# A change to a kernel

A Trainium2 kernel in raw Bass. Each change is traced through the code before it is run; then its result is given, and at the end why.

## The inputs

The reference program's inputs, by name, type and shape:

~~~text
x: float32 [16, 128, 128]
ctx_1024: float32 [16, 128, 128]
L0_xattn_igate_w: float32 [8, 384]
L0_xattn_igate_b: float32 [8]
L0_xattn_fgate_w: float32 [8, 384]
L0_xattn_fgate_b: float32 [8]
L0_xattn_ln_scale: float32 [128]
L0_ffn_k0: bool [256, 512]
L0_ffn_k1: bool [512, 512]
L0_ffn_k2: bool [512, 128]
L0_ffn_s0: float32 []
L0_ffn_s1: float32 []
L0_ffn_s2: float32 []
~~~

## The kernel

This version passes the check below.

~~~python
from contextlib import ExitStack
import concourse.bass as bass
from concourse import mybir
F32 = mybir.dt.float32
F16 = mybir.dt.float16
U8 = mybir.dt.uint8
ALU = mybir.AluOpType
ACT = mybir.ActivationFunctionType
B, S, D = 16, 128, 128
NH = 8
DH = D // NH
GB = 4
NG = B // GB
FFN_LAG = GB + 3
SLOTS = B + FFN_LAG + 1
FB = 3
F = 512
FT = F // 128
VW = 32
ONE = DH
TOK = GB * S
LN_EPS = 1e-5
EPS = 1e-6
LOWEST = -3.0e38
NEVER = 1e30
QK_SCALE = 1.0 / DH ** 0.5
X2_SCALE = 2.0 ** 12
W0_SCALE = 2.0 ** -4
W1_SCALE = 2.0 ** -9
OUT_SCALE = 8.0 / (X2_SCALE * W0_SCALE * W1_SCALE)
def ffn_of_slot(n):
    f, r = divmod(n - FFN_LAG, GB)
    early, late = (([(f - 1, 8)], [(f, 0), (f, 1)]), ([(f, 2), (f, 3)], [(f, 4)]),
                   ([(f, 5)], [(f, 6)]), ([(f, 7)], []))[r]
    return tuple([(i, m) for i, m in part if 0 <= i < NG] for part in (early, late))
def xattn_ffn(nc, x, ctx_in, igate_w, igate_b, fgate_w, fgate_b, ln_scale, k0, k1, k2, s0, s1, s2, running_max, out):
    with ExitStack() as stack:
        def sb(name, shape, dt=F32):
            return stack.enter_context(nc.sbuf_tensor(name, shape, dt))
        def ps(name, shape, dt=F32):
            return stack.enter_context(nc.psum_tensor(name, shape, dt))
        def sem(name):
            return stack.enter_context(nc.semaphore(name))
        ident = sb("ident", [128, 128])
        ident16 = sb("ident16", [128, 128], F16)
        gate_rows = sb("gate_rows", [2 * NH, 3 * D])
        wq = sb("wq", [128, 2, VW])
        wkv = sb("wkv", [128, 2, VW])
        bias_in = sb("bias_in", [NH, 2])
        gate_b = sb("gate_b", [128, 2])
        lns = sb("lns", [128, D])
        minus_half = sb("minus_half", [128, 1])
        s_in = sb("s_in", [128, 3])
        s_work = sb("s_work", [128, 8])
        k0_in = sb("k0_in", [128, 2, F], U8)
        k1_in = sb("k1_in", [128, FT, F], U8)
        k2_in = sb("k2_in", [128, FT, D], U8)
        w0 = sb("w0", [128, F], F16)
        w1 = sb("w1", [128, FT, F], F16)
        w2 = sb("w2", [128, FT, D], F16)
        xs = sb("xs", [128, B, D])
        cs_in = sb("cs_in", [128, B, D])
        vals = sb("vals", [128, 2, GB, NH, VW])
        xn = sb("xn", [128, 2 * GB, D])
        st_q = sb("st_q", [128, GB, 6])
        mv_q = sb("mv_q", [128, GB, 2])
        ve_q = sb("ve_q", [128, GB])
        rs_q = sb("rs_q", [128, GB])
        qcT = sb("qcT", [128, 2, GB, 2, S])
        q_heads = sb("q_heads", [128, 2, GB, NH, S])
        f_min = sb("f_min", [128, S])
        f_abs = sb("f_abs", [128, S])
        f_exp = sb("f_exp", [128, S])
        f_ln = sb("f_ln", [128, S])
        cumf = sb("cumf", [128, S])
        a_row = sb("a_row", [128, S])
        max_row = sb("max_row", [128, 2, S])
        m_row = sb("m_row", [128, S])
        aT = sb("aT", [128, 2, GB, VW])
        em = sb("em", [128, 2, GB, VW])
        maxb = sb("maxb", [128, 2, GB, NH, S])
        dmat = sb("dmat", [128, 2, NH, S])
        cmat = sb("cmat", [128, 2, NH, S])
        oT = sb("oT", [128, 2, 2, S])
        den = sb("den", [128, 2, NH])
        hatt = sb("hatt", [128, 2, D])
        st_h = sb("st_h", [128, 2, 6])
        mv_h = sb("mv_h", [128, 2, 2])
        ve_h = sb("ve_h", [128, 2])
        rs_h = sb("rs_h", [128, 2])
        hsc = sb("hsc", [128, 2, D])
        x1 = sb("x1", [128, 3, GB, D])
        st_x = sb("st_x", [128, 2, 6])
        mv_x = sb("mv_x", [128, 2, 2])
        ve_x = sb("ve_x", [128, 2])
        rs_x = sb("rs_x", [128, 2])
        x2 = sb("x2", [128, 2, D])
        x2p = sb("x2p", [128, 2, 2, D], F16)
        x2T = sb("x2T", [128, 2, TOK], F16)
        h1 = sb("h1", [128, FT, 2, TOK], F16)
        h2 = sb("h2", [128, FT, 2, TOK], F16)
        outb = sb("outb", [128, 2, GB, D])
        pG = ps("pG", [128, 4, S])
        pS = ps("pS", [128, NH, S])
        pO = ps("pO", [128, 4, S])
        pX = ps("pX", [128, 2, TOK], F16)
        pF = [ps(f"pF{i}", [128, TOK], F32) for i in range(FB)]
        ctx_loaded = [sem(f"ctx_loaded{g}") for g in range(NG)]
        x_loaded = [sem(f"x_loaded{g}") for g in range(NG)]
        gatew_loaded = sem("gatew_loaded")
        ffnw_loaded = sem("ffnw_loaded")
        lns_loaded = sem("lns_loaded")
        consts_ready = sem("consts_ready")
        q_heads_cleared = sem("q_heads_cleared")
        cleared = sem("cleared")
        gatew_turned = sem("gatew_turned")
        gatew_ready = sem("gatew_ready")
        ffnw_ready = sem("ffnw_ready")
        q_stats = sem("q_stats")
        q_rstd = sem("q_rstd")
        xn_ready = sem("xn_ready")
        vals_ready = sem("vals_ready")
        turned = sem("turned")
        turned_out = sem("turned_out")
        gates_ready = sem("gates_ready")
        f_min_ready = sem("f_min_ready")
        f_ln_ready = sem("f_ln_ready")
        max_ready = sem("max_ready")
        m_ready = sem("m_ready")
        am_turned = sem("am_turned")
        am_ready = sem("am_ready")
        max_stored = sem("max_stored")
        max_spread = [[sem(f"max_spread{p}{j}") for j in range(GB)] for p in range(2)]
        heads_spread = [sem(f"heads_spread{p}") for p in range(2)]
        scores_ready = sem("scores_ready")
        exp_ready = sem("exp_ready")
        masked = sem("masked")
        c_ready = sem("c_ready")
        pv_ready = sem("pv_ready")
        oT_ready = sem("oT_ready")
        o_turned = sem("o_turned")
        o_read = sem("o_read")
        h_stats = sem("h_stats")
        h_centre = sem("h_centre")
        h_rstd = sem("h_rstd")
        x_stats = sem("x_stats")
        x_rstd = sem("x_rstd")
        x1_ready = sem("x1_ready")
        x2_ready = sem("x2_ready")
        x2_high = sem("x2_high")
        x2_low = sem("x2_low")
        x2_turned = sem("x2_turned")
        x2T_ready = sem("x2T_ready")
        ffn_sums = sem("ffn_sums")
        ffn_high = sem("ffn_high")
        ffn_low = sem("ffn_low")
        out_ready = sem("out_ready")
        out_stored = [sem(f"out_stored{p}") for p in range(2)]
        dve_own = sem("dve_own")
        act_own = sem("act_own")
        pool_own = sem("pool_own")
        def group_rows(dram, g):
            return dram[GB * g:GB * (g + 1)].rearrange("b s d -> s b d")
        def store(sp, g):
            sp.wait_ge(out_ready, g + 1)
            sp.dma_start(group_rows(out, g), outb[:, g % 2]).then_inc(out_stored[g % 2], 16)
        block = stack.enter_context(nc.Block())
        @block.sync
        def _(sp):
            def load_x(g):
                sp.dma_start(xs[:, GB * g:GB * (g + 1)], group_rows(x, g)).then_inc(x_loaded[g], 16)
            def load_ctx(g):
                sp.dma_start(cs_in[:, GB * g:GB * (g + 1)], group_rows(ctx_in, g)).then_inc(ctx_loaded[g], 16)
            load_x(0)
            for n, bias in enumerate((igate_b, fgate_b)):
                sp.dma_start(bias_in[:, n:n + 1], bias.rearrange("(h a) -> h a", a=1)).then_inc(gatew_loaded, 16)
            load_x(1)
            load_ctx(1)
            for k_dram, k_in in ((k0, k0_in), (k1, k1_in), (k2, k2_in)):
                sp.dma_start(k_in[:, :, :], k_dram.rearrange("(c p) n -> p c n", p=128)).then_inc(ffnw_loaded, 16)
            load_x(2)
            def spread_heads(g):
                sp.wait_ge(q_heads_cleared, g % 2 + 1)
                if g >= 2:
                    sp.wait_ge(scores_ready, 2 * GB * (g - 1))
                sp.wait_ge(turned_out, GB // 2 * (g + 1))
                for h in range(NH):
                    sp.dma_start(q_heads[DH * h:DH * (h + 1), g % 2, :, h],
                                  qcT[DH * h:DH * (h + 1), g % 2, :, 0]).then_inc(heads_spread[g % 2], 16)
            for g in range(NG):
                spread_heads(g)
                p = g % 2
                sp.wait_ge(max_ready, g + 1)
                sp.dma_start(running_max[g], max_row[:, p, :]).then_inc(max_stored, 16)
                sp.wait_ge(max_stored, 16 * (g + 1))
                if g >= 2:
                    sp.wait_ge(exp_ready, GB * (g - 1))
                for j in range(GB):
                    sp.dma_start(maxb[:, p, j],
                                 running_max[g:g + 1, 32 * j:32 * j + NH].broadcast_to([128, NH, S])).then_inc(max_spread[p][j], 16)
                if g == 0:
                    load_ctx(2)
                    load_x(3)
                    load_ctx(3)
            for g in range(NG):
                store(sp, g)
            for p in range(2):
                sp.wait_ge(out_stored[p], 16 * (NG // 2))
        @block.tensor
        def _(pe):
            def turn(pair):
                n = 2 * pair
                g = n // GB
                if n % GB == 0:
                    pe.wait_ge(ctx_loaded[g], 16)
                pe.wait_ge(xn_ready, n + 2)
                if pair == 0:
                    pe.wait_ge(gatew_ready, 1)
                elif pair % 2 == 0:
                    pe.wait_ge(am_ready, g)
                else:
                    pe.wait_ge(turned_out, pair)
                for i in range(2):
                    pe.transpose(pG[:, 2 * i], xn[:, (n + i) % (2 * GB)], ident[:, :])
                    last = pe.transpose(pG[:, 2 * i + 1], cs_in[:, n + i], ident[:, :])
                last.then_inc(turned, 1)
            def gates(g):
                pe.wait_ge(turned_out, GB // 2 * (g + 1))
                for n in range(2):
                    for part, w in enumerate((wq, wkv)):
                        for j in range(GB):
                            last = pe.matmul(pG[32 * j:32 * j + VW, n], w[:, n, :], qcT[:, g % 2, j, part],
                                             start=(part == 0), stop=(part == 1))
                last.then_inc(gates_ready, 1)
            def turn_am(g):
                pe.wait_ge(m_ready, g + 1)
                pe.transpose(pG[:, 2], a_row[:, :], ident[:, :])
                pe.transpose(pG[:, 3], m_row[:, :], ident[:, :]).then_inc(am_turned, 1)
            def scores(n):
                g, j = divmod(n, GB)
                if j == 0:
                    pe.wait_ge(heads_spread[g % 2], 16 * NH * (g // 2 + 1))
                for half in range(2):
                    if n >= 1:
                        pe.wait_ge(c_ready, 2 * (n - 1) + half + 1)
                    pe.matmul(pS[:, 4 * half:4 * half + 4].rearrange("p h s -> p (h s)"), qcT[:, g % 2, j, 1],
                              q_heads[:, g % 2, j, 4 * half:4 * half + 4].rearrange("p h s -> p (h s)"),
                              start=True, stop=True).then_inc(scores_ready, 1)
            def weigh(n):
                pe.wait_ge(vals_ready, n + 1)
                if n >= 1:
                    pe.wait_ge(o_read, n)
                for half in range(2):
                    pe.wait_ge(c_ready, 2 * n + half + 1)
                    for i in range(4):
                        h = 4 * half + i
                        last = pe.matmul(pO[32 * i:32 * i + VW, half], vals[:, n // GB % 2, n % GB, h],
                                         cmat[:, n % 2, h], start=True, stop=True)
                last.then_inc(pv_ready, 1)
            def turn_o(n):
                pe.wait_ge(oT_ready, n + 1)
                for half in range(2):
                    last = pe.transpose(pO[:, 2 + half], oT[:, n % 2, half], ident[:, :])
                last.then_inc(o_turned, 1)
            def turn_x2(n):
                g, j = divmod(n, GB)
                if j == 0 and g >= 1:
                    pe.wait_ge(x2T_ready, g)
                pe.wait_ge(x2_high, n + 1)
                pe.wait_ge(x2_low, n + 1)
                for part in range(2):
                    last = pe.transpose(pX[:, part, S * j:S * (j + 1)], x2p[:, n % 2, part], ident16[:, :])
                last.then_inc(x2_turned, 1)
            def ffn(f, m):
                if m == 2 * FT:
                    pe.wait_ge(ffn_low, 2 * FT * (f + 1))
                elif m >= FB:
                    pe.wait_ge(ffn_low, 2 * FT * f + m - FB + 1)
                elif f >= 1 and m == FB - 1:
                    pe.wait_ge(out_ready, f)
                elif f >= 1:
                    pe.wait_ge(ffn_low, 2 * FT * f + m - FB + 2)
                bank = pF[m % FB][:, :]
                if m < FT:
                    if m == 0:
                        pe.wait_ge(ffnw_ready, 1)
                        pe.wait_ge(x2T_ready, f + 1)
                    for part in range(2):
                        last = pe.matmul(bank, w0[:, 128 * m:128 * (m + 1)], x2T[:, part],
                                         start=(part == 0), stop=(part == 1))
                elif m < 2 * FT:
                    for k in range(FT):
                        pe.wait_ge(ffn_low, 2 * FT * f + k + 1)
                        for part in range(2):
                            last = pe.matmul(bank, w1[:, k, 128 * (m - FT):128 * (m - FT + 1)], h1[:, k, part],
                                             start=(k == 0 and part == 0), stop=(k == FT - 1 and part == 1))
                else:
                    for j in range(GB):
                        for k in range(FT):
                            for part in range(2):
                                last = pe.matmul(bank[:, D * j:D * (j + 1)], h2[:, k, part, S * j:S * (j + 1)],
                                                 w2[:, k], start=(k == 0 and part == 0),
                                                 stop=(k == FT - 1 and part == 1))
                last.then_inc(ffn_sums, 1)
            pe.wait_ge(consts_ready, 1)
            pe.wait_ge(gatew_loaded, 16 * 4)
            for part in range(3):
                last = pe.transpose(pG[:, part, 0:2 * NH], gate_rows[:, D * part:D * (part + 1)],
                                    ident[0:2 * NH, 0:2 * NH])
            for j in range(GB):
                last = pe.matmul(pG[32 * j:32 * j + VW, 3, 0:2], ident[0:NH, 0:VW], bias_in[:, :], start=True, stop=True)
            last.then_inc(gatew_turned, 1)
            turn(0)
            turn(1)
            gates(0)
            turn_am(0)
            turn(2)
            turn(3)
            for n in range(SLOTS):
                g, k = divmod(n, GB)
                prepare = n < B and g + 1 < NG
                early, late = ffn_of_slot(n)
                if prepare and k == 0:
                    gates(g + 1)
                if n < B:
                    scores(n)
                if prepare and k == 1:
                    turn_am(g + 1)
                if 0 <= n - 1 < B:
                    weigh(n - 1)
                if 0 <= n - 4 < B:
                    turn_x2(n - 4)
                if k == 3 and g + 2 < NG:
                    turn(2 * (g + 2))
                for f, m in early[:1]:
                    ffn(f, m)
                if 0 <= n - 1 < B:
                    turn_o(n - 1)
                if k == 3 and g + 2 < NG:
                    turn(2 * (g + 2) + 1)
                for f, m in early[1:] + late:
                    ffn(f, m)
        @block.scalar
        def _(act):
            own = [0]
            def step(ins):
                own[0] += 1
                ins.then_inc(act_own, 1)
                act.wait_ge(act_own, own[0])
            def turn_out(pair):
                g, j = divmod(2 * pair, GB)
                act.wait_ge(turned, pair + 1)
                if j == 0 and g >= 2:
                    act.wait_ge(scores_ready, 2 * GB * (g - 1))
                act.copy(qcT[:, g % 2, j:j + 2].rearrange("p j a s -> p (j a) s"), pG[:, :]).then_inc(turned_out, 1)
            def gate_logs(g):
                act.wait_ge(f_min_ready, g + 1)
                step(act.activation(f_abs[:, :], pG[:, 1], ACT.Abs, bias=gate_b[:, 1:2]))
                step(act.activation(f_exp[:, :], f_abs[:, :], ACT.Exp, scale=-1.0))
                act.activation(f_ln[:, :], f_exp[:, :], ACT.Ln, bias=1.0).then_inc(f_ln_ready, 1)
            def gate_out(g):
                act.wait_ge(am_turned, g + 1)
                if g >= 2:
                    act.wait_ge(o_read, GB * (g - 1))
                act.copy(aT[:, g % 2].rearrange("p j h -> p (j h)"), pG[:, 2])
                e = em[:, g % 2].rearrange("p j h -> p (j h)")
                step(act.activation(e, pG[:, 3], ACT.Exp, scale=-1.0))
                act.activation(e, e, ACT.Copy, bias=EPS).then_inc(am_ready, 1)
            def decay(n, heads):
                if n >= B:
                    return
                g, j = divmod(n, GB)
                if heads[0] == 0:
                    act.wait_ge(am_ready, g + 1)
                    act.wait_ge(masked, n + 1)
                    if n >= 2:
                        act.wait_ge(c_ready, 2 * (n - 1))
                for h in heads:
                    last = act.activation(dmat[:, n % 2, h], maxb[:, g % 2, j, h], ACT.Exp,
                                          bias=aT[:, g % 2, j, h:h + 1], scale=-1.0)
                if heads[-1] == NH - 1:
                    last.then_inc(exp_ready, 1)
            def take_o(n):
                act.wait_ge(pv_ready, n + 1)
                if n >= 2:
                    act.wait_ge(o_turned, n - 1)
                act.copy(oT[:, n % 2], pO[:, 0:2]).then_inc(oT_ready, 1)
            def x2_take_high(n):
                act.wait_ge(x2_ready, n + 1)
                if n >= 2:
                    act.wait_ge(x2_turned, n - 1)
                act.copy(x2p[:, n % 2, 0], x2[:, n % 2]).then_inc(x2_high, 1)
            def high(f, m):
                if m == 2 * FT:
                    return
                act.wait_ge(ffn_sums, (2 * FT + 1) * f + m + 1)
                dst = h1 if m < FT else h2
                if m == 0 and f >= 1:
                    act.wait_ge(ffn_sums, (2 * FT + 1) * f)
                act.activation(dst[:, m % FT, 0], pF[m % FB][:, :], ACT.Relu).then_inc(ffn_high, 1)
            act.preload_act_table_set("natural_log_exp_and_others")
            act.dma_start(cs_in[:, 0:GB], group_rows(ctx_in, 0)).then_inc(ctx_loaded[0], 16)
            act.dma_start(gate_rows[0:NH, :], igate_w).then_inc(gatew_loaded, 16)
            act.dma_start(gate_rows[NH:2 * NH, :], fgate_w).then_inc(gatew_loaded, 16)
            act.dma_start(lns[:, :], ln_scale.rearrange("(a d) -> a d", a=1).broadcast_to([128, D])).then_inc(lns_loaded, 16)
            for i, s in enumerate((s0, s1, s2)):
                act.dma_start(s_in[:, i:i + 1], s.rearrange("(a d) -> a d", a=1).broadcast_to([128, 1])).then_inc(ffnw_loaded, 16)
            act.wait_ge(consts_ready, 1)
            turn_out(0)
            turn_out(1)
            gate_logs(0)
            gate_out(0)
            turn_out(2)
            turn_out(3)
            decay(0, range(NH))
            for n in range(SLOTS):
                g, k = divmod(n, GB)
                prepare = n < B and g + 1 < NG
                for f, m in ffn_of_slot(n - 1)[1]:
                    high(f, m)
                if prepare and k == 0:
                    gate_logs(g + 1)
                if prepare and k == 1:
                    gate_out(g + 1)
                decay(n + 1, range(0, 3))
                if 0 <= n - 1 < B:
                    take_o(n - 1)
                if k == 3 and g + 2 < NG:
                    turn_out(2 * (g + 2))
                if 0 <= n - 3 < B:
                    x2_take_high(n - 3)
                decay(n + 1, range(3, 6))
                for f, m in ffn_of_slot(n)[0]:
                    high(f, m)
                if k == 3 and g + 2 < NG:
                    turn_out(2 * (g + 2) + 1)
                decay(n + 1, range(6, NH))
        @block.vector
        def _(dve):
            own = [0]
            def mark(ins):
                own[0] += 1
                ins.then_inc(dve_own, 1)
                return own[0]
            def step(ins):
                dve.wait_ge(dve_own, mark(ins))
            def q_statistics(n):
                if n >= B:
                    return None
                if n % GB == 0:
                    dve.wait_ge(x_loaded[n // GB], 16)
                return mark(dve.bn_stats(st_q[:, n % GB], xs[:, n]))
            def q_moments(n, stats):
                if n >= B:
                    return
                dve.wait_ge(dve_own, stats)
                if n >= GB:
                    dve.wait_ge(q_rstd, n - GB + 1)
                dve.bn_aggr(mv_q[:, n % GB], st_q[:, n % GB]).then_inc(q_stats, 1)
            def norm_q(n):
                if n >= B:
                    return
                dve.wait_ge(q_rstd, n + 1)
                dve.wait_ge(q_stats, n + 1)
                if n >= 2 * GB and n % 2 == 0:
                    dve.wait_ge(turned, (n - 2 * GB) // 2 + 1)
                dve.tensor_scalar(xn[:, n % (2 * GB)], xs[:, n], mv_q[:, n % GB, 0:1], rs_q[:, n % GB:n % GB + 1],
                                  ALU.subtract, ALU.mult).then_inc(xn_ready, 1)
            def forget_min(g):
                dve.wait_ge(gates_ready, g + 1)
                dve.tensor_scalar(f_min[:, :], pG[:, 1], gate_b[:, 1:2], 0.0, ALU.add, ALU.min).then_inc(f_min_ready, 1)
            def gate_scans(g):
                dve.wait_ge(f_ln_ready, g + 1)
                dve.wait_ge(f_min_ready, g + 1)
                step(dve.tensor_tensor_scan(cumf[:, :], f_min[:, :], f_ln[:, :], 0.0, ALU.add, ALU.subtract))
                if g >= 1:
                    dve.wait_ge(am_turned, g)
                step(dve.scalar_tensor_tensor(out=a_row[:, :], in0=pG[:, 0], scalar=gate_b[:, 0:1], in1=cumf[:, :],
                                              op0=ALU.add, op1=ALU.subtract))
                if g >= 2:
                    dve.wait_ge(max_stored, 16 * (g - 1))
                dve.tensor_tensor_scan(max_row[:, g % 2], a_row[:, :], a_row[:, :], LOWEST,
                                       ALU.max, ALU.max).then_inc(max_ready, 1)
                dve.wait_ge(max_ready, g + 1)
                dve.tensor_tensor(m_row[:, :], cumf[:, :], max_row[:, g % 2], ALU.add).then_inc(m_ready, 1)
            def make_c(n):
                dve.wait_ge(exp_ready, n + 1)
                if n >= 2:
                    dve.wait_ge(pv_ready, n - 1)
                for half in range(2):
                    part = slice(4 * half, 4 * half + 4)
                    dve.wait_ge(scores_ready, 2 * n + half + 1)
                    dve.scalar_tensor_tensor(out=cmat[:, n % 2, part].rearrange("p h s -> p (h s)"),
                                             in0=pS[:, part].rearrange("p h s -> p (h s)"), scalar=QK_SCALE,
                                             in1=dmat[:, n % 2, part].rearrange("p h s -> p (h s)"),
                                             op0=ALU.mult, op1=ALU.mult).then_inc(c_ready, 1)
            def by_head(n):
                return pO[:, 2:4].rearrange("p a (i v) -> p (a i) v", v=VW)
            def normalizer_1(n):
                dve.wait_ge(o_turned, n + 1)
                dve.wait_ge(am_ready, n // GB + 1)
                return mark(dve.scalar_tensor_tensor(out=den[:, n % 2], in0=by_head(n)[:, :, ONE], scalar=EPS,
                                                     in1=em[:, n // GB % 2, n % GB, 0:NH],
                                                     op0=ALU.subtract, op1=ALU.max, reverse0=True))
            def normalizer_2(n, before):
                dve.wait_ge(dve_own, before)
                return mark(dve.scalar_tensor_tensor(out=den[:, n % 2], in0=by_head(n)[:, :, ONE], scalar=EPS,
                                                     in1=den[:, n % 2], op0=ALU.add, op1=ALU.max))
            def normalizer_3(n, before):
                dve.wait_ge(dve_own, before)
                return mark(dve.reciprocal(den[:, n % 2], den[:, n % 2]))
            def head_out(n, before):
                dve.wait_ge(dve_own, before)
                dve.tensor_tensor(hatt[:, n % 2].rearrange("p (h d) -> p h d", d=DH), by_head(n)[:, :, 0:DH],
                                  den[:, n % 2].unsqueeze(2).broadcast_to([128, NH, DH]), ALU.mult).then_inc(o_read, 1)
            def h_statistics(n):
                dve.wait_ge(o_read, n + 1)
                return mark(dve.bn_stats(st_h[:, n % 2], hatt[:, n % 2]))
            def h_moments(n, before):
                dve.wait_ge(dve_own, before)
                dve.bn_aggr(mv_h[:, n % 2], st_h[:, n % 2]).then_inc(h_stats, 1)
            def h_centred(n):
                if n == 0:
                    dve.wait_ge(lns_loaded, 16)
                dve.wait_ge(h_stats, n + 1)
                dve.scalar_tensor_tensor(out=hsc[:, n % 2], in0=hatt[:, n % 2], scalar=mv_h[:, n % 2, 0:1],
                                         in1=lns[:, :], op0=ALU.subtract, op1=ALU.mult).then_inc(h_centre, 1)
            def residual(n):
                g, j = divmod(n, GB)
                if j == 0 and g >= 3:
                    dve.wait_ge(out_ready, g - 2)
                dve.wait_ge(h_centre, n + 1)
                dve.wait_ge(h_rstd, n + 1)
                dve.scalar_tensor_tensor(out=x1[:, g % 3, j], in0=hsc[:, n % 2], scalar=rs_h[:, n % 2:n % 2 + 1],
                                         in1=xs[:, n], op0=ALU.mult, op1=ALU.add).then_inc(x1_ready, 1)
            def x_statistics(n):
                dve.wait_ge(x1_ready, n + 1)
                return mark(dve.bn_stats(st_x[:, n % 2], x1[:, n // GB % 3, n % GB]))
            def x_moments(n, before):
                dve.wait_ge(dve_own, before)
                dve.bn_aggr(mv_x[:, n % 2], st_x[:, n % 2]).then_inc(x_stats, 1)
            def norm_x(n):
                e = n % 2
                dve.wait_ge(x_rstd, n + 1)
                dve.wait_ge(x_stats, n + 1)
                if n >= 2:
                    dve.wait_ge(x2_low, n - 1)
                dve.tensor_scalar(x2[:, e], x1[:, n // GB % 3, n % GB], mv_x[:, e, 0:1], rs_x[:, e:e + 1],
                                  ALU.subtract, ALU.mult).then_inc(x2_ready, 1)
            def take_x2T(g):
                dve.wait_ge(x2_turned, GB * (g + 1))
                if g >= 1:
                    dve.wait_ge(ffn_sums, (2 * FT + 1) * (g - 1) + FT)
                dve.tensor_copy(x2T[:, :, :], pX[:, :, :]).then_inc(x2T_ready, 1)
            def low(f, m):
                if m == 2 * FT:
                    dve.wait_ge(ffn_sums, (2 * FT + 1) * (f + 1))
                    if f >= 2:
                        dve.wait_ge(out_stored[f % 2], 16 * (f // 2))
                    dve.scalar_tensor_tensor(out=outb[:, f % 2].rearrange("p j d -> p (j d)"), in0=pF[m % FB][:, :],
                                             scalar=s_work[:, 7:8], in1=x1[:, f % 3].rearrange("p j d -> p (j d)"),
                                             op0=ALU.mult, op1=ALU.add).then_inc(out_ready, 1)
                    return
                dve.wait_ge(ffn_high, 2 * FT * f + m + 1)
                dst = h1 if m < FT else h2
                dve.scalar_tensor_tensor(out=dst[:, m % FT, 1], in0=pF[m % FB][:, :], scalar=0.0, in1=dst[:, m % FT, 0],
                                         op0=ALU.max, op1=ALU.subtract).then_inc(ffn_low, 1)
            def ffn_weights():
                dve.wait_ge(ffnw_loaded, 16 * 6)
                step(dve.tensor_scalar(s_work[:, 0:2], s_in[:, 0:2], 0.0, 2.0, ALU.is_ge, ALU.mult))
                step(dve.tensor_scalar(s_work[:, 0:2], s_work[:, 0:2], 1.0, None, ALU.subtract))
                step(dve.tensor_tensor(s_work[:, 2:4], s_work[:, 0:2], s_in[:, 0:2], ALU.mult))
                step(dve.tensor_scalar(s_work[:, 4:5], s_work[:, 0:1], W0_SCALE, None, ALU.mult))
                step(dve.tensor_scalar(s_work[:, 5:6], s_work[:, 1:2], 2.0 * W1_SCALE, None, ALU.mult))
                step(dve.tensor_scalar(s_work[:, 6:7], s_work[:, 1:2], W1_SCALE, None, ALU.mult))
                step(dve.tensor_tensor(s_work[:, 7:8], s_work[:, 2:3], s_work[:, 3:4], ALU.mult))
                step(dve.tensor_tensor(s_work[:, 7:8], s_work[:, 7:8], s_in[:, 2:3], ALU.mult))
                step(dve.tensor_scalar(s_work[:, 7:8], s_work[:, 7:8], OUT_SCALE, None, ALU.mult))
                step(dve.tensor_tensor(w0[:, :], k0_in[:, 0], k0_in[:, 1], ALU.subtract))
                step(dve.tensor_scalar(w0[:, :], w0[:, :], s_work[:, 4:5], None, ALU.mult))
                step(dve.tensor_scalar(w1[:, :, :], k1_in[:, :, :], s_work[:, 5:6], s_work[:, 6:7],
                                       ALU.mult, ALU.subtract))
                dve.tensor_scalar(w2[:, :, :], k2_in[:, :, :], 2.0, 1.0, ALU.mult, ALU.subtract).then_inc(ffnw_ready, 1)
            def gate_cols(part):
                return pG[:, part, 0:2 * NH].rearrange("p (n h) -> p n h", n=2)
            step(dve.memset(wq[:, :, :], 0.0))
            dve.memset(wkv[:, :, :], 0.0).then_inc(cleared, 1)
            dve.wait_ge(cleared, 1)
            def q_group(g):
                at = q_statistics(GB * g)
                for n in range(GB * g, GB * (g + 1)):
                    after = q_statistics(n + 1) if n + 1 < GB * (g + 1) else None
                    q_moments(n, at)
                    at = after
            def norm_group(g):
                for n in range(GB * g, GB * (g + 1)):
                    norm_q(n)
            q_group(0)
            dve.wait_ge(gatew_turned, 1)
            step(dve.tensor_copy(gate_b[:, :], pG[:, 3, 0:2]))
            step(dve.tensor_copy(wq[:, :, 0:NH], gate_cols(0)))
            step(dve.tensor_copy(wkv[:, :, 0:NH], gate_cols(1)))
            dve.tensor_tensor(wkv[:, :, 0:NH], gate_cols(2), wkv[:, :, 0:NH], ALU.add).then_inc(gatew_ready, 1)
            norm_group(0)
            q_group(1)
            norm_group(1)
            forget_min(0)
            gate_scans(0)
            ffn_weights()
            q_moments(2 * GB, q_statistics(2 * GB))
            for n in range(SLOTS):
                g, k = divmod(n, GB)
                prepare = n < B and g + 1 < NG
                before = ffn_of_slot(n - 1)[1]
                early, late = ffn_of_slot(n)
                behind = 0 <= n - 1 < B
                for f, m in before:
                    low(f, m)
                if prepare and k == 0:
                    forget_min(g + 1)
                if n < B:
                    make_c(n)
                if 0 <= n - 3 < B:
                    norm_x(n - 3)
                if 0 <= n - 2 < B:
                    residual(n - 2)
                q_at = q_statistics(n + 2 * GB + 1)
                if 0 <= n - 2 < B:
                    x_at = x_statistics(n - 2)
                if prepare and k == 0:
                    gate_scans(g + 1)
                if behind:
                    at = normalizer_1(n - 1)
                norm_q(n + 2 * GB)
                if behind:
                    at = normalizer_2(n - 1, at)
                q_moments(n + 2 * GB + 1, q_at)
                if 0 <= n - 2 < B:
                    x_moments(n - 2, x_at)
                if behind:
                    at = normalizer_3(n - 1, at)
                    head_out(n - 1, at)
                for f, m in early[:1]:
                    low(f, m)
                if behind:
                    at = h_statistics(n - 1)
                if (n - FFN_LAG) % GB == 0 and 0 <= (n - FFN_LAG) // GB < NG:
                    take_x2T((n - FFN_LAG) // GB)
                for f, m in early[1:]:
                    low(f, m)
                if behind:
                    h_moments(n - 1, at)
                if behind:
                    h_centred(n - 1)
        @block.gpsimd
        def _(pool):
            own = [0]
            def step(ins):
                own[0] += 1
                ins.then_inc(pool_own, 1)
                pool.wait_ge(pool_own, own[0])
            def rstd(dst, var, work, scale):
                step(pool.tensor_scalar(work, var, LN_EPS, scale, ALU.add, ALU.mult))
                return pool.tensor_tensor(dst, work, minus_half[:, :], ALU.pow)
            def q_scale(n, count=1):
                if n >= B:
                    return
                e = n % GB
                pool.wait_ge(q_stats, n + count)
                if n >= GB:
                    pool.wait_ge(xn_ready, n + count - GB)
                step(pool.tensor_scalar(ve_q[:, e:e + count], mv_q[:, e:e + count, 1], LN_EPS, None, ALU.add))
                pool.tensor_tensor(rs_q[:, e:e + count], ve_q[:, e:e + count],
                                   minus_half[:, :].broadcast_to([128, count]), ALU.pow).then_inc(q_rstd, count)
            def take_values(n):
                if n >= B:
                    return
                g, j = divmod(n, GB)
                if j == 0:
                    pool.wait_ge(ctx_loaded[g], 16)
                if n >= 2 * GB:
                    pool.wait_ge(pv_ready, n - 2 * GB + 1)
                pool.tensor_copy(vals[:, g % 2, j, :, 0:DH], cs_in[:, n].rearrange("p (h d) -> p h d", d=DH)).then_inc(vals_ready, 1)
            def mask(n):
                if n >= B:
                    return
                g, j = divmod(n, GB)
                pool.wait_ge(max_spread[g % 2][j], 16 * (g // 2 + 1))
                pool.affine_select(out=maxb[:, g % 2, j], in_=maxb[:, g % 2, j], compare_op=ALU.is_ge, fill=NEVER,
                                   base=0, pattern=[[0, NH], [1, S]], channel_multiplier=-1).then_inc(masked, 1)
            def h_scale(n):
                e = n % 2
                pool.wait_ge(h_stats, n + 1)
                if n >= 2:
                    pool.wait_ge(x1_ready, n - 1)
                rstd(rs_h[:, e:e + 1], mv_h[:, e, 1:2], ve_h[:, e:e + 1], 1.0).then_inc(h_rstd, 1)
            def x_scale(n):
                e = n % 2
                pool.wait_ge(x_stats, n + 1)
                if n >= 2:
                    pool.wait_ge(x2_ready, n - 1)
                rstd(rs_x[:, e:e + 1], mv_x[:, e, 1:2], ve_x[:, e:e + 1], X2_SCALE ** -2).then_inc(x_rstd, 1)
            def x2_take_low(n):
                pool.wait_ge(x2_high, n + 1)
                pool.tensor_tensor(x2p[:, n % 2, 1], x2[:, n % 2], x2p[:, n % 2, 0], ALU.subtract).then_inc(x2_low, 1)
            step(pool.memset(minus_half[:, :], -0.5))
            step(pool.memset(ident[:, :], 0.0))
            step(pool.affine_select(out=ident[:, :], in_=ident[:, :], compare_op=ALU.not_equal, fill=1.0, base=0,
                                    pattern=[[-1, 128]], channel_multiplier=1))
            step(pool.tensor_copy(ident16[:, :], ident[:, :]))
            step(pool.memset(vals[:, :, :, :, DH:VW], 0.0))
            pool.memset(vals[:, :, :, :, ONE:ONE + 1], 1.0).then_inc(consts_ready, 1)
            pool.wait_ge(consts_ready, 1)
            q_scale(0, GB)
            pool.memset(q_heads[:, 0], 0.0).then_inc(q_heads_cleared, 1)
            q_scale(GB, GB)
            pool.memset(q_heads[:, 1], 0.0).then_inc(q_heads_cleared, 1)
            for n in range(GB):
                take_values(n)
            mask(0)
            mask(1)
            q_scale(2 * GB)
            for n in range(SLOTS):
                if n % GB != 2:
                    mask(n + 2)
                if 0 <= n - 3 < B:
                    x2_take_low(n - 3)
                if n % GB == 2:
                    mask(n + 2)
                q_scale(n + 2 * GB + 1)
                if 0 <= n - 2 < B:
                    x_scale(n - 2)
                take_values(n + GB)
                if 0 <= n - 1 < B:
                    h_scale(n - 1)
_INS = ['x', 'ctx_1024', 'L0_xattn_igate_w', 'L0_xattn_igate_b', 'L0_xattn_fgate_w', 'L0_xattn_fgate_b',
        'L0_xattn_ln_scale', 'L0_ffn_k0', 'L0_ffn_k1', 'L0_ffn_k2', 'L0_ffn_s0', 'L0_ffn_s1', 'L0_ffn_s2']
def kernel(**inputs):
    import numpy as np
    import concourse.bacc as bacc
    from concourse.bass_utils import run_bass_kernel_spmd
    nc = bacc.Bacc("TRN2", target_bir_lowering=False, num_devices=1)
    arrays, args = {}, []
    for name in _INS:
        a = np.ascontiguousarray(inputs[name])
        arrays[f"in_{name}"] = a
        args.append(nc.dram_tensor(f"in_{name}", a.shape, mybir.dt.from_np(a.dtype), kind="ExternalInput").ap())
    running_max = nc.dram_tensor("running_max", [NG, 128, S], F32, kind="Internal").ap()
    out = nc.dram_tensor("out", [B, S, D], F32, kind="ExternalOutput").ap()
    xattn_ffn(nc, *args, running_max, out)
    result = run_bass_kernel_spmd(nc, [arrays], core_ids=[0])
    return result.results[0]["out"]
~~~

## The check

Each version is built for the chip and then run in the instruction-level simulator with its race detector on. The run must end, and the outputs must be finite and agree with the reference within bounds. A version can fail by a data race, a semaphore race, a deadlock, NaN or inf, wrong values, a read of memory that it has not written, or a refusal by the build. The simulator fills memory that was never written with NaN and refuses most reads of bytes that still belong to an earlier tile.

## Change 1, to the kernel above

~~~diff
--- before.py
+++ after.py
@@ -11,14 +11,17 @@
 DH = D // NH
 GB = 4
 NG = B // GB
-FFN_LAG = GB + 3
+FG = 2
+NF = B // FG
+FFN_LAG = 5
 SLOTS = B + FFN_LAG + 1
 FB = 3
 F = 512
 FT = F // 128
 VW = 32
 ONE = DH
-TOK = GB * S
+TOK = FG * S
+XR = 3 * GB
 LN_EPS = 1e-5
 EPS = 1e-6
 LOWEST = -3.0e38
@@ -29,10 +32,10 @@
 W1_SCALE = 2.0 ** -9
 OUT_SCALE = 8.0 / (X2_SCALE * W0_SCALE * W1_SCALE)
 def ffn_of_slot(n):
-    f, r = divmod(n - FFN_LAG, GB)
-    early, late = (([(f - 1, 8)], [(f, 0), (f, 1)]), ([(f, 2), (f, 3)], [(f, 4)]),
-                   ([(f, 5)], [(f, 6)]), ([(f, 7)], []))[r]
-    return tuple([(i, m) for i, m in part if 0 <= i < NG] for part in (early, late))
+    f, r = divmod(n - FFN_LAG, FG)
+    early, late = (([(f - 1, 7)], [(f - 1, 8), (f, 0), (f, 1)]),
+                   ([(f, 2), (f, 3)], [(f, 4), (f, 5), (f, 6)]))[r]
+    return tuple([(i, m) for i, m in part if 0 <= i < NF] for part in (early, late))
 def xattn_ffn(nc, x, ctx_in, igate_w, igate_b, fgate_w, fgate_b, ln_scale, k0, k1, k2, s0, s1, s2, running_max, out):
     with ExitStack() as stack:
         def sb(name, shape, dt=F32):
@@ -89,21 +92,21 @@
         ve_h = sb("ve_h", [128, 2])
         rs_h = sb("rs_h", [128, 2])
         hsc = sb("hsc", [128, 2, D])
-        x1 = sb("x1", [128, 3, GB, D])
+        x1 = sb("x1", [128, XR, D])
         st_x = sb("st_x", [128, 2, 6])
         mv_x = sb("mv_x", [128, 2, 2])
         ve_x = sb("ve_x", [128, 2])
         rs_x = sb("rs_x", [128, 2])
         x2 = sb("x2", [128, 2, D])
         x2p = sb("x2p", [128, 2, 2, D], F16)
-        x2T = sb("x2T", [128, 2, TOK], F16)
+        x2T = sb("x2T", [128, 2, 2, TOK], F16)
         h1 = sb("h1", [128, FT, 2, TOK], F16)
         h2 = sb("h2", [128, FT, 2, TOK], F16)
-        outb = sb("outb", [128, 2, GB, D])
+        outb = sb("outb", [128, 2, FG, D])
         pG = ps("pG", [128, 4, S])
         pS = ps("pS", [128, NH, S])
         pO = ps("pO", [128, 4, S])
-        pX = ps("pX", [128, 2, TOK], F16)
+        pX = ps("pX", [128, 2, 2, TOK], F16)
         pF = [ps(f"pF{i}", [128, TOK], F32) for i in range(FB)]
         ctx_loaded = [sem(f"ctx_loaded{g}") for g in range(NG)]
         x_loaded = [sem(f"x_loaded{g}") for g in range(NG)]
@@ -161,9 +164,10 @@
         pool_own = sem("pool_own")
         def group_rows(dram, g):
             return dram[GB * g:GB * (g + 1)].rearrange("b s d -> s b d")
-        def store(sp, g):
-            sp.wait_ge(out_ready, g + 1)
-            sp.dma_start(group_rows(out, g), outb[:, g % 2]).then_inc(out_stored[g % 2], 16)
+        def store(sp, f):
+            sp.wait_ge(out_ready, f + 1)
+            sp.dma_start(out[FG * f:FG * (f + 1)].rearrange("b s d -> s b d"),
+                         outb[:, f % 2]).then_inc(out_stored[f % 2], 16)
         block = stack.enter_context(nc.Block())
         @block.sync
         def _(sp):
@@ -202,10 +206,10 @@
                     load_ctx(2)
                     load_x(3)
                     load_ctx(3)
-            for g in range(NG):
-                store(sp, g)
+            for f in range(NF):
+                store(sp, f)
             for p in range(2):
-                sp.wait_ge(out_stored[p], 16 * (NG // 2))
+                sp.wait_ge(out_stored[p], 16 * (NF // 2))
         @block.tensor
         def _(pe):
             def turn(pair):
@@ -263,13 +267,13 @@
                     last = pe.transpose(pO[:, 2 + half], oT[:, n % 2, half], ident[:, :])
                 last.then_inc(o_turned, 1)
             def turn_x2(n):
-                g, j = divmod(n, GB)
-                if j == 0 and g >= 1:
-                    pe.wait_ge(x2T_ready, g)
+                f, j = divmod(n, FG)
+                if j == 0 and f >= 2:
+                    pe.wait_ge(x2T_ready, f - 1)
                 pe.wait_ge(x2_high, n + 1)
                 pe.wait_ge(x2_low, n + 1)
                 for part in range(2):
-                    last = pe.transpose(pX[:, part, S * j:S * (j + 1)], x2p[:, n % 2, part], ident16[:, :])
+                    last = pe.transpose(pX[:, f % 2, part, S * j:S * (j + 1)], x2p[:, n % 2, part], ident16[:, :])
                 last.then_inc(x2_turned, 1)
             def ffn(f, m):
                 if m == 2 * FT:
@@ -280,13 +284,13 @@
                     pe.wait_ge(out_ready, f)
                 elif f >= 1:
                     pe.wait_ge(ffn_low, 2 * FT * f + m - FB + 2)
-                bank = pF[m % FB][:, :]
+                bank = pF[m % FB][:, 0:TOK]
                 if m < FT:
                     if m == 0:
                         pe.wait_ge(ffnw_ready, 1)
                         pe.wait_ge(x2T_ready, f + 1)
                     for part in range(2):
-                        last = pe.matmul(bank, w0[:, 128 * m:128 * (m + 1)], x2T[:, part],
+                        last = pe.matmul(bank, w0[:, 128 * m:128 * (m + 1)], x2T[:, f % 2, part],
                                          start=(part == 0), stop=(part == 1))
                 elif m < 2 * FT:
                     for k in range(FT):
@@ -295,7 +299,7 @@
                             last = pe.matmul(bank, w1[:, k, 128 * (m - FT):128 * (m - FT + 1)], h1[:, k, part],
                                              start=(k == 0 and part == 0), stop=(k == FT - 1 and part == 1))
                 else:
-                    for j in range(GB):
+                    for j in range(FG):
                         for k in range(FT):
                             for part in range(2):
                                 last = pe.matmul(bank[:, D * j:D * (j + 1)], h2[:, k, part, S * j:S * (j + 1)],
@@ -326,18 +330,18 @@
                     scores(n)
                 if prepare and k == 1:
                     turn_am(g + 1)
+                if k == 3 and g + 2 < NG:
+                    turn(2 * (g + 2))
                 if 0 <= n - 1 < B:
                     weigh(n - 1)
                 if 0 <= n - 4 < B:
                     turn_x2(n - 4)
                 if k == 3 and g + 2 < NG:
-                    turn(2 * (g + 2))
+                    turn(2 * (g + 2) + 1)
                 for f, m in early[:1]:
                     ffn(f, m)
                 if 0 <= n - 1 < B:
                     turn_o(n - 1)
-                if k == 3 and g + 2 < NG:
-                    turn(2 * (g + 2) + 1)
                 for f, m in early[1:] + late:
                     ffn(f, m)
         @block.scalar
@@ -397,7 +401,7 @@
                 dst = h1 if m < FT else h2
                 if m == 0 and f >= 1:
                     act.wait_ge(ffn_sums, (2 * FT + 1) * f)
-                act.activation(dst[:, m % FT, 0], pF[m % FB][:, :], ACT.Relu).then_inc(ffn_high, 1)
+                act.activation(dst[:, m % FT, 0], pF[m % FB][:, 0:TOK], ACT.Relu).then_inc(ffn_high, 1)
             act.preload_act_table_set("natural_log_exp_and_others")
             act.dma_start(cs_in[:, 0:GB], group_rows(ctx_in, 0)).then_inc(ctx_loaded[0], 16)
             act.dma_start(gate_rows[0:NH, :], igate_w).then_inc(gatew_loaded, 16)
@@ -423,17 +427,17 @@
                 if prepare and k == 1:
                     gate_out(g + 1)
                 decay(n + 1, range(0, 3))
+                if k == 3 and g + 2 < NG:
+                    turn_out(2 * (g + 2))
                 if 0 <= n - 1 < B:
                     take_o(n - 1)
                 if k == 3 and g + 2 < NG:
-                    turn_out(2 * (g + 2))
+                    turn_out(2 * (g + 2) + 1)
                 if 0 <= n - 3 < B:
                     x2_take_high(n - 3)
                 decay(n + 1, range(3, 6))
                 for f, m in ffn_of_slot(n)[0]:
                     high(f, m)
-                if k == 3 and g + 2 < NG:
-                    turn_out(2 * (g + 2) + 1)
                 decay(n + 1, range(6, NH))
         @block.vector
         def _(dve):
@@ -526,16 +530,15 @@
                 dve.scalar_tensor_tensor(out=hsc[:, n % 2], in0=hatt[:, n % 2], scalar=mv_h[:, n % 2, 0:1],
                                          in1=lns[:, :], op0=ALU.subtract, op1=ALU.mult).then_inc(h_centre, 1)
             def residual(n):
-                g, j = divmod(n, GB)
-                if j == 0 and g >= 3:
-                    dve.wait_ge(out_ready, g - 2)
+                if n >= XR and n % FG == 0:
+                    dve.wait_ge(out_ready, (n - XR) // FG + 1)
                 dve.wait_ge(h_centre, n + 1)
                 dve.wait_ge(h_rstd, n + 1)
-                dve.scalar_tensor_tensor(out=x1[:, g % 3, j], in0=hsc[:, n % 2], scalar=rs_h[:, n % 2:n % 2 + 1],
+                dve.scalar_tensor_tensor(out=x1[:, n % XR], in0=hsc[:, n % 2], scalar=rs_h[:, n % 2:n % 2 + 1],
                                          in1=xs[:, n], op0=ALU.mult, op1=ALU.add).then_inc(x1_ready, 1)
             def x_statistics(n):
                 dve.wait_ge(x1_ready, n + 1)
-                return mark(dve.bn_stats(st_x[:, n % 2], x1[:, n // GB % 3, n % GB]))
+                return mark(dve.bn_stats(st_x[:, n % 2], x1[:, n % XR]))
             def x_moments(n, before):
                 dve.wait_ge(dve_own, before)
                 dve.bn_aggr(mv_x[:, n % 2], st_x[:, n % 2]).then_inc(x_stats, 1)
@@ -545,25 +548,25 @@
                 dve.wait_ge(x_stats, n + 1)
                 if n >= 2:
                     dve.wait_ge(x2_low, n - 1)
-                dve.tensor_scalar(x2[:, e], x1[:, n // GB % 3, n % GB], mv_x[:, e, 0:1], rs_x[:, e:e + 1],
+                dve.tensor_scalar(x2[:, e], x1[:, n % XR], mv_x[:, e, 0:1], rs_x[:, e:e + 1],
                                   ALU.subtract, ALU.mult).then_inc(x2_ready, 1)
-            def take_x2T(g):
-                dve.wait_ge(x2_turned, GB * (g + 1))
-                if g >= 1:
-                    dve.wait_ge(ffn_sums, (2 * FT + 1) * (g - 1) + FT)
-                dve.tensor_copy(x2T[:, :, :], pX[:, :, :]).then_inc(x2T_ready, 1)
+            def take_x2T(f):
+                dve.wait_ge(x2_turned, FG * (f + 1))
+                if f >= 2:
+                    dve.wait_ge(ffn_sums, (2 * FT + 1) * (f - 2) + FT)
+                dve.tensor_copy(x2T[:, f % 2], pX[:, f % 2]).then_inc(x2T_ready, 1)
             def low(f, m):
                 if m == 2 * FT:
                     dve.wait_ge(ffn_sums, (2 * FT + 1) * (f + 1))
                     if f >= 2:
                         dve.wait_ge(out_stored[f % 2], 16 * (f // 2))
-                    dve.scalar_tensor_tensor(out=outb[:, f % 2].rearrange("p j d -> p (j d)"), in0=pF[m % FB][:, :],
-                                             scalar=s_work[:, 7:8], in1=x1[:, f % 3].rearrange("p j d -> p (j d)"),
+                    dve.scalar_tensor_tensor(out=outb[:, f % 2].rearrange("p j d -> p (j d)"), in0=pF[m % FB][:, 0:TOK],
+                                             scalar=s_work[:, 7:8], in1=x1[:, FG * f % XR:FG * f % XR + FG].rearrange("p j d -> p (j d)"),
                                              op0=ALU.mult, op1=ALU.add).then_inc(out_ready, 1)
                     return
                 dve.wait_ge(ffn_high, 2 * FT * f + m + 1)
                 dst = h1 if m < FT else h2
-                dve.scalar_tensor_tensor(out=dst[:, m % FT, 1], in0=pF[m % FB][:, :], scalar=0.0, in1=dst[:, m % FT, 0],
+                dve.scalar_tensor_tensor(out=dst[:, m % FT, 1], in0=pF[m % FB][:, 0:TOK], scalar=0.0, in1=dst[:, m % FT, 0],
                                          op0=ALU.max, op1=ALU.subtract).then_inc(ffn_low, 1)
             def ffn_weights():
                 dve.wait_ge(ffnw_loaded, 16 * 6)
@@ -607,7 +610,9 @@
             forget_min(0)
             gate_scans(0)
             ffn_weights()
-            q_moments(2 * GB, q_statistics(2 * GB))
+            for n in range(2 * GB, 2 * GB + 2):
+                q_moments(n, q_statistics(n))
+            norm_q(2 * GB)
             for n in range(SLOTS):
                 g, k = divmod(n, GB)
                 prepare = n < B and g + 1 < NG
@@ -624,17 +629,17 @@
                     norm_x(n - 3)
                 if 0 <= n - 2 < B:
                     residual(n - 2)
-                q_at = q_statistics(n + 2 * GB + 1)
+                q_at = q_statistics(n + 2 * GB + 2)
                 if 0 <= n - 2 < B:
                     x_at = x_statistics(n - 2)
                 if prepare and k == 0:
                     gate_scans(g + 1)
                 if behind:
                     at = normalizer_1(n - 1)
-                norm_q(n + 2 * GB)
+                norm_q(n + 2 * GB + 1)
                 if behind:
                     at = normalizer_2(n - 1, at)
-                q_moments(n + 2 * GB + 1, q_at)
+                q_moments(n + 2 * GB + 2, q_at)
                 if 0 <= n - 2 < B:
                     x_moments(n - 2, x_at)
                 if behind:
@@ -644,8 +649,8 @@
                     low(f, m)
                 if behind:
                     at = h_statistics(n - 1)
-                if (n - FFN_LAG) % GB == 0 and 0 <= (n - FFN_LAG) // GB < NG:
-                    take_x2T((n - FFN_LAG) // GB)
+                if (n - FFN_LAG) % FG == 0 and 0 <= n - FFN_LAG < B:
+                    take_x2T((n - FFN_LAG) // FG)
                 for f, m in early[1:]:
                     low(f, m)
                 if behind:
@@ -720,6 +725,7 @@
             mask(0)
             mask(1)
             q_scale(2 * GB)
+            q_scale(2 * GB + 1)
             for n in range(SLOTS):
                 if n % GB != 2:
                     mask(n + 2)
@@ -727,7 +733,7 @@
                     x2_take_low(n - 3)
                 if n % GB == 2:
                     mask(n + 2)
-                q_scale(n + 2 * GB + 1)
+                q_scale(n + 2 * GB + 2)
                 if 0 <= n - 2 < B:
                     x_scale(n - 2)
                 take_values(n + GB)
~~~

### Trace

1. The hunks in order.
   - Constants: FG=2, NF=8, FFN_LAG=5, TOK=256, XR=12. The line `SLOTS = B + FFN_LAG + 1` stays and becomes 22.
   - `ffn_of_slot`: period 2, with (f-1,8) now in a late list.
   - Buffers: `x1` is a ring of 12, `x2T` and `pX` gain a parity dimension, `outb` holds 2 rows per parity, and `pF` shrinks through TOK.
   - `store` and the final wait on SP: NF groups, semaphores `out_ready` and `out_stored`.
   - PE: `turn_x2` parity and wait, `ffn` operands, `turn` moved ahead of `weigh` and `turn_o`.
   - ACT: `high` slice, `turn_out` moved.
   - DVE: `residual`, `x_statistics`, `norm_x`, `take_x2T`, `low`, and q work one image earlier.
   - Pool: `q_scale` one image earlier.

2. q pipeline. Before the loop DVE issues moments 8 and 9 and then `norm_q(8)`. `q_moments(9)` needs `q_rstd` 6, given by the second `q_scale(GB, GB)` (total 8). Pool's `q_scale(9)` needs `q_stats` 10 and `xn_ready` 6, both given before the loop. In slot n, `norm_q(n+9)` needs `q_rstd` n+10, posted by Pool in slot n-1 (`q_scale(n+9)`). `xn` entry reuse: `norm_q(8)` waits `turned` 1, which covers images 0 and 1; `norm_q(10)` waits `turned` 2. At n=6 the last real image, 15, is normalized; later calls return. This closes.

3. The moved turns. At slot 3 (g=0), `turn(4)` needs `am_ready` 2 and `xn_ready` 10. `gate_out(1)` ran at slot 1 and `norm_q(9)` at slot 0. `turn(5)` needs `turned_out` 5; ACT issues `turn_out(4)` before `take_o(2)`, so no cycle forms with `weigh(2)`. `turn_out(4)` needs `scores_ready` 8, and `scores(3)` precedes the turn on PE. The second round at slot 7 has the same shape with image numbers raised by 4. Ordered.

4. `pX` is 2·2·256·2 = 2048 bytes, the size of one bank. Can PE write one parity while DVE reads the other? `turn_x2(2f+2)` is in PE slot 2f+6. In slot 2f+5 PE already passed `pe.wait_ge(x2T_ready, f + 1)` for `ffn(f, 0)`, which is posted by `take_x2T(f)`. The read is therefore complete before the write, in every group. Own-parity reuse is covered by the same wait. `x2T[f % 2]` is overwritten only after `ffn_sums` 9(f-2)+4, the last m<FT of f-2.

5. `x1` ring: `residual(12)` waits `out_ready` 1, posted by `low(0, 8)`, which reads rows 0 and 1. `residual(14)` waits 2. Groups of 2 never straddle row 12. `outb`: `low(2, 8)` waits `out_stored[0]` 16 and `low(4, 8)` waits 32; each parity has one store outstanding, so counts are unambiguous. SP reaches its first store once `max_ready` 4 has come (DVE slot 8), while `low(2, 8)` sits at the start of slot 12. No cycle.

6. FFN bank reuse. `ffn(f,0)` waits `ffn_low` 8f-1, which is (f-1,6) in bank 0. `ffn(f,1)` waits 8f, which is (f-1,7). `ffn(f,2)` waits `out_ready` f, which is (f-1,8). Later m wait for m-3. The wait of `ffn(f,2)`, early in slot 2f+6, is met by DVE's first work in that slot. `high(f,0)` waits `ffn_sums` 9f, so h1 is free.

7. `pF` size: 256·4 = 1024 bytes each. If the raw allocator packs tightly after 2+4+2+2 KiB, pF0 and pF1 occupy one bank. PE's `ffn(0,1)` follows `ffn(0,0)` with no wait on ACT's `high(0,0)`, which reads pF0. The Trainium skill states that two engines on one bank and quadrant collide even at different columns. Whether `psum_tensor` rounds up to a bank is not printed, so this stays possible: separate banks if padded (16 KiB total, which fits), a bank conflict if packed.

8. The slot range, run by hand.
   - Slot 5: f=0, r=0: early (-1,7) is filtered, late (0,0),(0,1).
   - Slot 6: early (0,2),(0,3), late (0,4),(0,5),(0,6).
   - Slot 7: early (0,7), late (0,8),(1,0),(1,1).
   - Slot 19: early (6,7), late (6,8),(7,0),(7,1).
   - Slot 20: early (7,2),(7,3), late (7,4),(7,5),(7,6).
   - Slot 21: divmod(16,2)=(8,0), so early (7,7), late (7,8); (8,0) and (8,1) are filtered.
   - `range(SLOTS)` is 0..21. PE issues `early[1:] + late` in the same slot, so `ffn(7,8)` is issued in slot 21.

9. Does DVE take that last result? It handles late items through `before = ffn_of_slot(n - 1)[1]`, one slot afterwards. Item (7,8) would need slot 22. In slot 21 `before` is (7,4),(7,5),(7,6), and `early` gives only (7,7). No code follows the DVE loop. So `low(7, 8)` is never issued. In the old schedule slot 23 gave (3,8) as early, which `early[:1]` handled in the same slot; moving item 8 into the late list removed that.

10. Consequence: the only increment of `out_ready` is in `low(f, 8)`, called for f=0..6, total 7. SP runs `for f in range(NF): store(sp, f)`; at f=7 it issues `sp.wait_ge(out_ready, 8)`. The semaphore stays at 7 for ever, and the final `out_stored[1]` wait for 64 is never reached. This holds on every schedule.

11. Weighing. The missing `low(7, 8)` is certain from the printed lines and leaves SP waiting. The bank sharing of pF0 and pF1 would be met earlier, around slot 5, yet depends on unprinted placement. The forecast is a hang at the last store, with a bank conflict as the alternative.

Verdict before the run: it deadlocks (chance of passing: 2 in 100).

### Result

The version deadlocked.

~~~text
DeadlockException: Deadlock detected!
simulate(): machine quiescent with 5 timeline(s) still parked — deadlock:
  Core 0: SP is stuck at I-151 (DMACopy, kernel.py:169): out_ready (Sem163) is 7 and must be >= 8. Everything found on this core that adds to it has run; DVE I-2677 (TensorScalarPtr, kernel.py:563) is the last in program order.
  Core 0: PL is stuck at I-3055 (EventSemaphore, just after kernel.py:710): barrier_Pool_Activation_PE_DVE_SP_gather (Sem96) is 3 and must be >= 4. SP I-3052 (Drain, just after kernel.py:169) would add 1, but comes 3 instructions after I-151, where SP is stuck.
  Core 0: ACT is stuck at I-3047 (EventSemaphore, just after kernel.py:404): barrier_Pool_Activation_PE_DVE_SP_release (Sem97) is 0 and must be >= 1. PL I-3056 (EventSemaphore) would add 4, but comes 1 instruction after I-3055, where PL is stuck.
  Core 0: DVE is stuck at I-3051 (EventSemaphore, just after kernel.py:569): barrier_Pool_Activation_PE_DVE_SP_release (Sem97) is 0 and must be >= 1. PL I-3056 (EventSemaphore) would add 4, but comes 1 instruction after I-3055, where PL is stuck.
  Core 0: PE is stuck at I-3049 (EventSemaphore, just after kernel.py:305): barrier_Pool_Activation_PE_DVE_SP_release (Sem97) is 0 and must be >= 1. PL I-3056 (EventSemaphore) would add 4, but comes 1 instruction after I-3055, where PL is stuck.
~~~

## Trying a fix

Steps 9 and 10 found this fault: SP at I-151 needs `out_ready` 8 and has 7, because `low(7, 8)` needs slot 22. A repair must let DVE reach that slot; raising `SLOTS` does so without changing the item order or any wait.

~~~diff
--- before.py
+++ after.py
@@ -15,5 +15,5 @@
 NF = B // FG
 FFN_LAG = 5
-SLOTS = B + FFN_LAG + 1
+SLOTS = B + FFN_LAG + 2
 FB = 3
 F = 512
~~~

Slot 22 has `before` equal to (7,8), so `low(7, 8)` brings `out_ready` to 8 and the eighth store brings `out_stored[1]` to 64. Its own early and late lists are filtered empty, and every other guarded call is out of range, so no engine repeats work. The remaining risk is the placement of the 1024-byte `pF` tensors from step 7, or wrong values that the hang hid. The first seven groups ran without a report, which makes both unlikely. Chance of passing: 93 in 100.

The patched version passed the check.

The run confirms that the added trip supplies the missing increment and the last store, in the simulator and not on a chip. The patch cures the fault and gives up no part of the change. The paragraph before the patch says "A repair must let DVE reach that slot", which is too strong: `low(7, 8)` issued after the DVE loop would also supply it. It also takes the first seven groups as a sign against wrong values, but the run that hung did not end and gave no comparison with the reference; the values are borne out only by the patched run.

## Why change 1 failed

The rule comes from the code: DVE takes late items through `before = ffn_of_slot(n - 1)[1]`, so the trip after the one that holds the last late item has to exist, or that item's work has to be issued after the loop. Before the change, item 8 sat in an early list and was consumed in its own trip. By the code a chip would be harmed too: SP would wait for ever and the last two images would not be stored. That is not run on hardware.

The trace in hindsight. The forecast was right. Steps 8 to 10 decided it and hold. Step 7 rested on unprinted PSUM placement and was left open. The patched version keeps the same 1024-byte `pF` tensors and passed, so the check reported no bank conflict; that settles nothing about the chip. Step 6 leaves out that `ffn(f, 8)` waits for more than item 5: its wait is for `ffn_low` 8(f+1), which is (f,7).

To carry over. When a schedule table moves an item into a list that another engine consumes one trip later, run the last trip on each engine and count the final group's increments against the last wait.
